# A change to a kernel

A Trainium2 kernel in Tile. Each change is traced through the code before it is run; then its result is given, and at the end why.

## The inputs

From the reference program:

~~~python
kernel_name = 'mk_xattn_ffn_d2_seqx_r8_9b742b'
~~~

The reference program's inputs, by name, type and shape:

~~~text
x: float32 [128, 64, 128]
ctx_1024: float32 [128, 64, 128]
mask_SxS2_ik0: int32 [64, 64]
mask_Bx1x1xS2_if1: int32 [128, 1, 1, 64]
L0_xattn_Wq: float32 [128, 128]
L0_xattn_bq: float32 [128]
L0_xattn_Wk: float32 [128, 128]
L0_xattn_bk: float32 [128]
L0_xattn_Wv: float32 [128, 128]
L0_xattn_bv: float32 [128]
L0_xattn_Wo: float32 [128, 128]
L0_xattn_bo: float32 [128]
L0_ffn_Wr: float32 [8, 128]
L0_ffn_Wqkv: float32 [8, 128, 384]
L0_ffn_Wo: float32 [8, 128, 128]
L1_xattn_sa_wq: float32 [128, 128]
L1_xattn_sa_bq: float32 [128]
L1_xattn_sa_wk: float32 [128, 128]
L1_xattn_sa_bk: float32 [128]
L1_xattn_sa_wv: float32 [128, 128]
L1_xattn_sa_bv: float32 [128]
L1_xattn_sa_wo: float32 [128, 128]
L1_xattn_sa_bo: float32 [128]
L1_xattn_ca_wq: float32 [128, 128]
L1_xattn_ca_bq: float32 [128]
L1_xattn_ca_wk: float32 [128, 128]
L1_xattn_ca_bk: float32 [128]
L1_xattn_ca_wv: float32 [128, 128]
L1_xattn_ca_bv: float32 [128]
L1_xattn_ca_wo: float32 [128, 128]
L1_xattn_ca_bo: float32 [128]
L1_xattn_ff_w1: float32 [128, 512]
L1_xattn_ff_b1: float32 [512]
L1_xattn_ff_w2: float32 [512, 128]
L1_xattn_ff_b2: float32 [128]
L1_xattn_g1: float32 [128]
L1_xattn_b1: float32 [128]
L1_xattn_g2: float32 [128]
L1_xattn_b2: float32 [128]
L1_xattn_g3: float32 [128]
L1_xattn_b3: float32 [128]
L1_ffn_router_w: float32 [16, 128]
L1_ffn_bias: float32 [16]
L1_ffn_gate_w: float32 [16, 128, 128]
L1_ffn_up_w: float32 [16, 128, 128]
L1_ffn_down_w: float32 [16, 128, 128]
L1_ffn_sh_gate_w: float32 [128, 256]
L1_ffn_sh_up_w: float32 [128, 256]
L1_ffn_sh_down_w: float32 [256, 128]
~~~

## The kernel

This version passes the check below. Parts that the changes do not touch are left out, as marked.

~~~python
import math
from contextlib import ExitStack, contextmanager
import numpy as np
import concourse.bass as bass
import concourse.tile as tile
from concourse import mybir
from concourse.masks import make_identity
from concourse._compat import with_exitstack
F32 = mybir.dt.float32
I32 = mybir.dt.int32
AF = mybir.ActivationFunctionType
ALU = mybir.AluOpType
AX = mybir.AxisListType
PSUM = bass.MemoryType.PSUM
DRAM = bass.MemoryType.DRAM
P = 128
S = 64
NB = 8
CH = NB * S
T = CH // P
NH = 16
HD = P // NH
NP = NH // 2
NR = 4
E0 = 8
KT = 8
ROT = 64
E1 = 16
NG, TKG, TOPK = 4, 2, 4
EPG = E1 // NG
NEG = -1.0e30
HUGE = 3.0e38
VECS = [
# ... lines 34 to 38 left out
ROWS = [
# ... lines 40 to 47 left out
C_M4, C_BM, C_RK, C_COS, C_SIN, C_TRI, C_END = 0, 4, 132, 134, 198, 262, 518
# ... lines 49 to 68 left out
class Banks:
    def __init__(self, pool, slots):
        self.tile, self.slots = pool.tile, slots
class Buf:
    def __init__(self, pool, shape, name, tag, slots, dtype, real=None, turn=None):
        self.name, self.turn, self.line = name, turn, False
        self.pool, self.shape, self.tag, self.slots, self.dtype, self.real = pool, shape, tag, slots, dtype, real
        self.writers, self.readers, self.left, self.free_at, self.slot = [], [], 0, 0.0, None
class View:
    def __init__(self, buf, shadow, steps=()):
        self.buf, self.shadow, self.steps = buf, shadow, steps
    def __getitem__(self, k):
        return View(self.buf, self.shadow[k], self.steps + (("__getitem__", (k,), {}),))
    def rearrange(self, pattern, **kw):
        return View(self.buf, rearranged(self.shadow, pattern, **kw), self.steps + (("rearrange", (pattern,), kw),))
    def unsqueeze(self, i):
        return View(self.buf, np.expand_dims(self.shadow, i), self.steps + (("unsqueeze", (i,), {}),))
    def to_broadcast(self, shape):
        return View(self.buf, np.broadcast_to(self.shadow, shape), self.steps + (("to_broadcast", (shape,), {}),))
    def place(self):
        v = self.buf.real
        for name, args, kw in self.steps:
            v = getattr(v, name)(*args, **kw)
        return v
def elements(v):
    shape = v.shadow.shape if isinstance(v, View) else v.shape
    return math.prod(shape[1:])
# ... lines 96 to 99 left out
class Op:
    def __init__(self, n, engine, chunk):
        self.n, self.engine, self.chunk = n, engine, chunk
        self.calls, self.us, self.late, self.mode = [], 0.0, 0.1, None
        self.deps, self.then, self.waits, self.ready, self.start, self.end = set(), [], 0, 0.0, 0.0, 0.0
        self.bufs, self.news, self.line_up, self.done = [], [], [], False
class Plan:
    def __init__(self, tc, window, prompt=(), pace=0):
        self.prompt, self.pace = prompt, pace
        self.tc, self.nc, self.window = tc, tc.nc, window
        self.ops, self.chunk, self.group = [], 0, None
        self.tags, self.turns = {}, {}
        nc = tc.nc
        self.V, self.A, self.G, self.T, self.Y = (
            Recorder(self, e, n) for e, n in ((nc.vector, "V"), (nc.scalar, "A"), (nc.gpsimd, "G"), (nc.tensor, "T"), (nc.sync, "Y"))
        )
    def new(self, pool, shape, name, slots, dtype=F32, tag=None, in_turn=False):
        tag = name if tag is None else tag
        turn = None
        if in_turn:
            turn = self.turns.setdefault(tag, [0, 0])
            turn[0] += 1
            turn = (turn, turn[0])
        return View(Buf(pool, shape, name, tag, slots, dtype, turn=turn), np.broadcast_to(np.int8(0), shape))
    def held(self, tile):
        return View(Buf(None, list(tile.shape), None, None, 0, None, tile), np.broadcast_to(np.int8(0), list(tile.shape)))
    @contextmanager
    def one(self, us=None, line_up=()):
        self.group = []
        yield
        calls, self.group = self.group, None
        op = self._add(calls, us)
        op.line_up = [v.buf for v in line_up]
        for b in op.line_up:
            b.line = True
# ... lines 135 to 140 left out
    def _add(self, calls, us):
        op = Op(len(self.ops), calls[0][0], self.chunk)
        op.calls = calls
# ... lines 144 to 146 left out
        outs, ins = [], []
        for engine, _, method, args, kw in calls:
# ... lines 149 to 179 left out
    def free_slots(self, b):
        return self.tags.setdefault((id(b.pool), b.tag), [0.0] * b.slots)
# ... lines 182 to 186 left out
    def run(self):
# ... lines 188 to 195 left out
        cand = {e: [op for op in ops if not op.waits and op.engine == e] for e in "VAGTY"}
# ... lines 197 to 201 left out
        order, done = [], 0
        while done < len(ops):
            oldest = min(c for c, n in left_of.items() if n)
            best = None
            for e, c in cand.items():
                pick = None
                for op in c:
                    if op.chunk > oldest + self.window:
                        continue
# ... lines 211 to 220 stand in the diff
                        continue
                    if pick is None or t < pick[0] - 0.02 or (t < pick[0] + 0.02 and op.rank < pick[1].rank):
                        pick = (t, op)
# ... lines 224 to 230 stand in the diff
                b.slot = min((s for s in range(b.slots)), key=lambda s: slots[s])
                slots[b.slot] = math.inf
                if b.turn:
                    b.turn[0][1] += 1
                if b.line:
                    lines[b.tag].pop(0)
            for b in op.line_up:
                lines.setdefault(b.tag, []).append(b)
            us = op.us
            if op.engine == "T" and op.mode != mode:
# ... lines 241 to 260 left out
        order.sort(key=lambda op: (op.start, op.n))
# ... lines 262 to 271 left out
class Recorder:
    def __init__(self, plan, eng, name):
        self.plan, self.eng, self.name = plan, eng, name
    def __getattr__(self, method):
        return lambda *args, **kw: self.plan.record(self.name, self.eng, method, args, kw)
def duration(engine, method, out, args, kw):
    n = elements(out)
    if engine == "T":
        if method == "transpose":
            return 0.11, 0.3, (128, False)
        lhsT, rhs = kw["lhsT"], kw["rhs"]
        k, m = (lhsT.shadow if isinstance(lhsT, View) else lhsT).shape[:2]
        one = max(0.00084 * n, 0.00087 * max(m, 64))
# ... lines 285 to 306 stand in the diff
    nc.sync.dma_start(out=cst, in_=a["consts"])
    vec = const.tile([P, len(VECS) + 4], F32, name="vec")
    nc.sync.dma_start(out=vec, in_=a["vecs"])
    col = {n: vec[:, i : i + 1] for i, n in enumerate(VECS)}
    ff_b1 = [vec[:, len(VECS) + i : len(VECS) + i + 1] for i in range(4)]
# ... lines 312 to 315 left out
    nc.scalar.dma_start(out=rows_t, in_=a["rows"].unsqueeze(0).to_broadcast([P, len(ROWS), P]))
    row = {n: rows_t[:, i, :] for i, n in enumerate(ROWS)}
    over_t = lambda r: r.unsqueeze(1).to_broadcast([P, T, P])
    ones = const.tile([P, S], F32, name="ones")
    nc.vector.memset(ones, 1.0)
# ... lines 321 to 337 stand in the diff
            G.tensor_tensor(rs, rs, same(2), ALU.add)
            V.reciprocal(rs, rs)
# ... lines 340 to 359 stand in the diff
            pl.V.tensor_scalar(dst, p, gamma, beta, ALU.mult, ALU.add)
# ... lines 361 to 369 stand in the diff
                nc.gpsimd.memset(t[:S, :, :, HD : HD + 1], 1.0)
                nc.gpsimd.memset(t[S:, :, :, V1 + HD : V1 + HD + 1], 1.0)
            self.v_bd = [pl.held(t) for t in v_bd]
            self.bk = {}
            for w in ("L0_xattn_", "L1_xattn_sa_", "L1_xattn_ca_"):
# ... lines 375 to 381 stand in the diff
            pl, sb, ps = self.pl, self.sb, self.ps
            V, A, G, T_ = pl.V, pl.A, pl.G, pl.T
# ... lines 384 to 390 stand in the diff
                    A.activation(kx[:, h], psk, AF.Identity, bias=self.bk[w][:, h : h + 1], scale=place)
                else:
# ... lines 393 to 399 stand in the diff
            for g in range(2):
                psv = m([P, 4, NP, 2, HD], "psv")
                with pl.one():
                    for j in range(4):
                        b = 4 * g + j
                        for u in range(2):
                            T_.matmul(
                                psv[u * S : (u + 1) * S, j].rearrange("p a h d -> p (a h d)"),
                                lhsT=kvT[:, b * S : (b + 1) * S], rhs=wv, start=True, stop=True,
# ... lines 409 to 422 stand in the diff
                            for g in range(NR):
                                part = slice(32 * g, 32 * g + 32)
                                T_.matmul(
                                    pss[g][j * S : (j + 1) * S, i].rearrange("p h k -> p (h k)"),
                                    lhsT=q[part, b * S : (b + 1) * S], rhs=kx[part, :, b * S : (b + 1) * S],
                                    start=True, stop=True,
                                )
                for g in range(NR):
                    s = sc[g]
# ... lines 432 to 438 stand in the diff
                for hf in range(2):
                    for i in range(2):
                        at = 2 * hf + i
                        with pl.one():
                            for p in range(4):
                                g, h = 2 * hf + p // 2, 2 * (p % 2)
                                T_.transpose(pst[at][:, p], sc[g][:, i, h : h + 2].rearrange("p h k -> p (h k)"), ident)
                        A.activation(e[at], pst[at], AF.Exp)
                        with pl.one():
                            for p in range(4):
                                for j in range(2):
                                    pair = 4 * hf + p
                                    T_.matmul(
                                        pso[j * S : (j + 1) * S, i, 2 * pair : 2 * pair + 2].rearrange("p h d -> p (h d)"),
                                        lhsT=e[at][:, p, j * S : (j + 1) * S], rhs=vb[:, 4 * n + 2 * i + j, pair, :],
                                        start=True, stop=True,
                                    )
                rc = pl.new(sb, [P, 2, NH], "rc", 2)
# ... lines 457 to 463 stand in the diff
                A.activation(aT[:, 2 * n * P : 2 * (n + 1) * P], psa.rearrange("p i f -> p (i f)"), AF.Identity, bias=bv)
            psw = m([P, T, P], "psw")
            with pl.one():
                for t in range(T):
                    T_.matmul(psw[:, t], lhsT=aT[:, t * P : (t + 1) * P], rhs=wo, start=True, stop=True)
            V.tensor_tensor(dst, resid, psw, ALU.add)
    def biases(m, raw):
        nc.vector.tensor_copy(m, raw)
        nc.vector.tensor_scalar(m, m, 0.0, NEG, ALU.is_equal, ALU.mult)
    def query_key_mask(pool, src):
        raw = pool.tile([P, S], I32, name="qk_raw")
        for j in range(2):
            nc.sync.dma_start(out=raw[j * S : (j + 1) * S], in_=src)
# ... lines 477 to 494 stand in the diff
            one, sb = pool("ra1"), pool("ra2")
            ps = banks(pool, a=4, b=4)
            pl = Plan(tc, 3)
            V, A, G, T_ = pl.V, pl.A, pl.G, pl.T
# ... lines 499 to 506 left out
            nc.vector.tensor_copy(spread, ident.unsqueeze(2).to_broadcast([P, P, KT]))
            def route(g):
                z = [normed(pl, xs[2 * g + i], sb) for i in range(2)]
                zT = [turned(pl, t, sb, ps, "b") for t in z]
                psl = pl.new(ps, [P, S], "psl", 4, tag="b")
                with pl.one():
                    for j in range(NS):
                        T_.matmul(
                            psl, lhsT=wr[:, P - E0 - E0 * j : 2 * P - E0 - E0 * j],
                            rhs=zT[j // NB][:, (j % NB) * S : (j % NB + 1) * S], start=j == 0, stop=j == NS - 1,
# ... lines 517 to 519 left out
                A.activation(sig, psl, AF.Sigmoid)
                top = pl.new(sb, [P, KT], "top", 1)
# ... lines 522 to 525 left out
                V.tensor_scalar(taken, left, 0.0, None, ALU.is_lt)
                cum = pl.new(sb, [P, S], "cum", 1)
                V.tensor_tensor_scan(cum, ones[:, :S], taken, 0.0, ALU.mult, ALU.add)
                V.tensor_tensor(rows[:, 0, :], cum, taken, ALU.mult)
                return z, rows
            def slots(t):
                return t.rearrange("p (e b r) -> p b e r", e=E0, b=NB)
            def natural(t):
                return t.rearrange("p (b e r) -> p b e r", e=E0, b=NB)
            xs = [pl.held(t) for t in x]
            na = lambda shape, name: pl.new(ps, shape, name, 4, tag="a")
            nb = lambda shape, name: pl.new(ps, shape, name, 4, tag="b")
            ns = lambda shape, name, n=2: pl.new(sb, shape, name, n)
            for c in range(NCH):
                pl.chunk = c
                if c % 2 == 0:
                    zs, rows = route(c // 2)
                z = zs[c % 2]
                psr = na([P, 4, 2, S], "psr")
# ... lines 545 to 600 left out
                pss, psv = nb([P, 4, P], "ra_pss"), nb([P, 4, P], "ra_psv")
# ... lines 602 to 610 left out
                sc = ns([P, 4, P], "sc")
# ... lines 612 to 622 left out
                pst = nb([P, 4, P], "ra_pst")
# ... lines 624 to 628 left out
                psa = nb([P, CH], "ra_psa")
# ... lines 630 to 641 left out
                with pl.one():
                    for t in range(4):
                        T_.transpose(psy[:, t], xp[:, t * P : (t + 1) * P], ident)
                y = ns([P, 4, P], "y")
                A.copy(y, psy)
                psz = nb([P, T, P], "psz")
                with pl.one():
                    for t in range(4):
                        T_.matmul(
# ... lines 651 to 857 stand in the diff
    p = np.arange(P)
    c[p, C_M4 + p // HD % NR] = 1.0
    same = p[:, None] // KT == p[None, :] // KT
    c[:, C_BM : C_BM + P] = np.where(same & (p[:, None] >= p[None, :]), 0.0, -1.0e30)
# ... lines 862 to 871 left out
def kernel(**inputs):
# ... lines 873 to 876 left out
    n_seq = g["x"].shape[0]
# ... lines 878 to 901 left out
~~~

## The check

Each version is built for the chip and then run in the instruction-level simulator with its race detector on. The run must end, and the outputs must be finite and agree with the reference within bounds. A version can fail by a data race, a semaphore race, a deadlock, NaN or inf, wrong values, a read of memory that it has not written, or a refusal by the build. The simulator fills memory that was never written with NaN and refuses most reads of bytes that still belong to an earlier tile. Tile gives a tile its slot at its first write; tiles of one tag take their slots in the order in which the code first writes them, while other ready work may be reordered; a deadlock over slots is found when the kernel is built.

## Change 1, to the kernel above

~~~diff
--- before.py
+++ after.py
@@ -211,10 +211,12 @@
                     t = max(free[e], op.ready)
                     if op.shares:
                         t = max(t, held_until["G" if e == "V" else "V"])
+                    same = {}
                     for b in op.news:
                         if b.turn and b.turn[1] != b.turn[0][1] + 1 or b.line and (lines.get(b.tag) or [None])[0] is not b:
                             t = math.inf
-                        t = max(t, min(self.free_slots(b)))
+                        t = max(t, sorted(self.free_slots(b))[same.get(b.tag, 0)])
+                        same[b.tag] = same.get(b.tag, 0) + 1
                         if b.tag in self.prompt and t < math.inf and not self.leaves(op, b):
                             t = math.inf
                     if t == math.inf:
@@ -224,7 +226,7 @@
                 if pick and (best is None or pick[0] < best[0]):
                     best = pick
             if best is None:
-                raise ValueError("no order: " + "; ".join(f"{op.engine} {op.calls[0][2]} {[b.tag for b in op.news]}" for c in cand.values() for op in c))
+                raise ValueError("no order: " + "; ".join(f"{op.engine} {op.chunk} {[b.name for b in op.bufs]} {[b.tag for b in op.news]}" for c in cand.values() for op in c if op.chunk <= oldest + self.window))
             t, op = best
             for b in op.news:
                 slots = self.tags[id(b.pool), b.tag]
@@ -285,22 +287,25 @@
         together = (4 if k <= 32 else 2 if k <= 64 else 1) * (2 if m <= 64 else 1)
         return 2 * one / together, 0.3, (min(k, 64) if k <= 32 else 128, m <= 64)
     if engine == "Y":
-        return 0.1, 3.0, None
-    for v in (*args[1:], *kw.values()):
-        if hasattr(v, "shape") or isinstance(v, View):
-            n = max(n, elements(v))
+        return 0.1, 2.5 + n * out.shadow.shape[0] * 5.0e-6 * 4, None
+    ins = [v for v in (*args[1:], *kw.values()) if hasattr(v, "shape") or isinstance(v, View)]
+    n = max([n, *map(elements, ins)])
     if engine == "A":
-        return 0.06 + n * 0.00083, 0.2, None
+        scaled = hasattr(kw.get("scale"), "shape") or isinstance(kw.get("scale"), View)
+        return (0.35 if scaled else 0.06) + n * 0.00083, 0.2, None
     if engine == "V":
-        return 0.06 + n / 960, 0.15, None
-    return (1.0 if kw.get("op") == ALU.pow or ALU.pow in args else 0.1 + n * 0.0019), 0.1, None
+        return 0.06 + n / 960 + (0.12 if method == "tensor_scalar" and len(ins) == 3 and n > P else 0.0), 0.15, None
+    if kw.get("op") == ALU.pow or ALU.pow in args:
+        return 1.0, 0.1, None
+    whole = [v for v in ins if isinstance(v, View) and not any(k[0] == "to_broadcast" for k in v.steps)]
+    return 0.1 + n * (0.0023 if len(whole) > 1 and min(map(elements, whole)) == n else 0.0019), 0.1, None
 @with_exitstack
 def two_layers(ctx: ExitStack, tc: tile.TileContext, a: dict, out: bass.AP):
     nc = tc.nc
     n_seq = a["x"].shape[0]
     NCH = n_seq // NB
     const = ctx.enter_context(tc.tile_pool(name="const", bufs=1))
-    stream = ctx.enter_context(tc.tile_pool(name="stream", bufs=1))
+    kept = ctx.enter_context(tc.tile_pool(name="kept", bufs=1, space=DRAM))
     ident = const.tile([P, P], F32, name="ident")
     make_identity(nc, ident)
     cst = const.tile([P, C_END], F32, name="cst")
@@ -321,17 +326,17 @@
     powers = const.tile([P, 4], F32, name="powers")
     for i, v in enumerate((-0.5, 0.5, 1.0e-5, -1.0)):
         nc.vector.memset(powers[:, i : i + 1], v)
-    x = [stream.tile([P, T, P], F32, name=f"x{c}", tag=f"x{c}") for c in range(NCH)]
-    cT = [stream.tile([P, CH], F32, name=f"cT{c}", tag=f"cT{c}") for c in range(NCH)]
-    def normed(pl, src, sb, affine=False):
+    x_mid = [kept.tile([P, T, P], F32, name=f"xm{c}", tag=f"xm{c}") for c in range(NCH)]
+    c_mid = [kept.tile([P, CH], F32, name=f"cm{c}", tag=f"cm{c}") for c in range(NCH)]
+    def normed(pl, src, sb, affine=False, role="", n=3):
         V, A, G = pl.V, pl.A, pl.G
-        st = pl.new(sb, [P, T, 6], "ln_st", 2)
-        mv = pl.new(sb, [P, T, 2], "ln_mv", 2)
+        st = pl.new(sb, [P, T, 6], "ln_st", 2, tag="ln_st" + role)
+        mv = pl.new(sb, [P, T, 2], "ln_mv", 2, tag="ln_mv" + role)
         for t in range(T):
             V.bn_stats(st[:, t], src[:, t])
         for t in range(T):
             V.bn_aggr(mv[:, t], st[:, t])
-        rs = pl.new(sb, [P, T], "ln_rs", 2)
+        rs = pl.new(sb, [P, T], "ln_rs", 2, tag="ln_rs" + role)
         same = lambda i: powers[:, i : i + 1].to_broadcast([P, T])
         if affine:
             G.tensor_tensor(rs, mv[:, :, 1], same(1), ALU.pow)
@@ -340,20 +345,20 @@
         else:
             G.tensor_tensor(rs, mv[:, :, 1], same(2), ALU.add)
             G.tensor_tensor(rs, rs, same(0), ALU.pow)
-        off = pl.new(sb, [P, T], "ln_off", 2)
+        off = pl.new(sb, [P, T], "ln_off", 2, tag="ln_off" + role)
         G.tensor_tensor(off, mv[:, :, 0], rs, ALU.mult)
         G.tensor_tensor(off, off, same(3), ALU.mult)
-        z = pl.new(sb, [P, T, P], "z", 3)
+        z = pl.new(sb, [P, T, P], "z", n, tag="z" + role)
         for t in range(T):
             A.activation(z[:, t], src[:, t], AF.Identity, bias=off[:, t : t + 1], scale=rs[:, t : t + 1])
         return z
-    def turned(pl, src, sb, ps, tag, gamma=None, beta=None, dst=None, in_turn=False):
-        p = pl.new(ps, [P, CH], "tr_ps", ps.slots[tag], tag=tag, in_turn=in_turn)
+    def turned(pl, src, sb, ps, tag, gamma=None, beta=None, dst=None, role="", n=2):
+        p = pl.new(ps, [P, CH], "tr_ps", ps.slots[tag], tag=tag)
         with pl.one():
             for t in range(T):
                 pl.T.transpose(p[:, t * P : (t + 1) * P], src[:, t], ident)
         if dst is None:
-            dst = pl.new(sb, [P, CH], "zT", 2)
+            dst = pl.new(sb, [P, CH], "zT", n, tag="zT" + role)
         if gamma is None:
             pl.A.copy(dst, p)
         else:
@@ -361,9 +366,9 @@
         return dst
     V1 = HD + 1
     class Attention:
-        def __init__(self, pl, pool, ps, n_v, n_kx):
+        def __init__(self, pl, pool, ps, n_v, n_kx, s, t, o="o"):
             one = pool("at1")
-            self.pl, self.sb, self.ps, self.n_kx = pl, pool("at2"), ps, n_kx
+            self.pl, self.sb, self.ps, self.n_kx, self.s, self.t, self.o = pl, pool("at2"), ps, n_kx, s, t, o
             v_bd = [one.tile([P, NB, NP, 2 * V1], F32, name=f"v_bd{i}", tag=f"v_bd{i}") for i in range(n_v)]
             for t in v_bd:
                 nc.gpsimd.memset(t, 0.0)
@@ -375,7 +380,7 @@
                 self.bk[w] = one.tile([P, NR], F32, name=f"bk{len(self.bk)}", tag=f"bk{len(self.bk)}")
                 nc.vector.tensor_scalar(self.bk[w], cst[:, C_M4 : C_M4 + NR], col[w + "bk"], None, ALU.mult)
             self.n = 0
-        def run(self, c, zT, kvT, w, resid, dst, mask=None):
+        def run(self, c, zT, kvT, w, resid, dst, mask=None, role=""):
             names = ("Wq", "Wk", "Wv", "Wo") if w == "L0_xattn_" else ("wq", "wk", "wv", "wo")
             wq, wk, wv, wo = (mat[w + n] for n in names)
             bq, bk, bv = (col[f"{w}b{n}"] for n in "qkv")
@@ -384,7 +389,7 @@
             m = lambda shape, name: pl.new(ps, shape, name, ps.slots["m"], tag="m")
             psk = m([P, CH], "psk")
             T_.matmul(psk, lhsT=wk, rhs=kvT, start=True, stop=True)
-            kx = pl.new(sb, [P, NR, CH], "kx", self.n_kx)
+            kx = pl.new(sb, [P, NR, CH], "kx", self.n_kx, tag="kx" + role)
             for h in range(NR):
                 place = cst[:, C_M4 + h : C_M4 + h + 1]
                 if h < 2:
@@ -393,7 +398,7 @@
                     V.tensor_scalar(kx[:, h], psk, bk, place, ALU.add, ALU.mult)
             psq = m([P, CH], "psq")
             T_.matmul(psq, lhsT=wq, rhs=zT, start=True, stop=True)
-            q = pl.new(sb, [P, CH], "q", self.n_kx)
+            q = pl.new(sb, [P, CH], "q", self.n_kx, tag="q" + role)
             V.tensor_scalar(q, psq, bq, 1.0 / math.sqrt(HD), ALU.add, ALU.mult)
             vb = self.v_bd[self.n % len(self.v_bd)]
             self.n += 1
@@ -409,14 +414,14 @@
                             )
                 A.copy(vb[:S, 4 * g : 4 * g + 4, :, 0:HD], psv[:S, :, :, 0, :])
                 A.copy(vb[S:, 4 * g : 4 * g + 4, :, V1 : V1 + HD], psv[S:, :, :, 1, :])
-            aT = pl.new(sb, [P, CH], "aT", 3)
+            aT = pl.new(sb, [P, CH], "aT", self.n_kx, tag="aT" + role)
             for n in range(2):
-                pss = [pl.new(ps, [P, 2, NR, S], f"s{g}", 1) for g in range(NR)]
+                pss = [pl.new(ps, [P, 2, NR, S], "pss", ps.slots[g], tag=g) for g in self.s]
                 sc = [pl.new(sb, [P, 2, NR, S], "sc", 8) for g in range(NR)]
-                pst = [pl.new(ps, [P, 4, P], "pst", 2, tag="t") for i in range(4)]
+                pst = [pl.new(ps, [P, 4, P], "pst", ps.slots[self.t], tag=self.t) for i in range(4)]
                 e = [pl.new(sb, [P, 4, P], "e", 4) for i in range(4)]
-                pso = pl.new(ps, [P, 2, NH, V1], "pso", 1, tag="o")
-                with pl.one(line_up=[*sc, *pst, *e, pso]):
+                pso = pl.new(ps, [P, 2, NH, V1], "pso", ps.slots[self.o], tag=self.o)
+                with pl.one(line_up=[*sc, pso, *pst, *e]):
                     for i in range(2):
                         for j in range(2):
                             b = 4 * n + 2 * i + j
@@ -432,7 +437,7 @@
                     if mask is None:
                         A.copy(s, pss[g])
                     else:
-                        V.tensor_tensor(s, pss[g], mask(4 * c + 2 * n), ALU.add)
+                        V.tensor_tensor(s, pss[g], mask(2 * n), ALU.add)
                     mx = pl.new(sb, [P, 2, NR], "mx", 4)
                     V.tensor_reduce(mx, s, AX.X, ALU.max)
                     G.tensor_tensor(s, s, mx.unsqueeze(3).to_broadcast([P, 2, NR, S]), ALU.subtract)
@@ -457,7 +462,7 @@
                 V.reciprocal(rc, pso[:, :, :, HD])
                 at = pl.new(sb, [P, 2, NH, HD], "at", 2)
                 V.tensor_tensor(at, pso[:, :, :, 0:HD], rc.unsqueeze(3).to_broadcast([P, 2, NH, HD]), ALU.mult)
-                psa = pl.new(ps, [P, 2, P], "psa", 2, tag="t")
+                psa = pl.new(ps, [P, 2, P], "psa", ps.slots[self.t], tag=self.t)
                 with pl.one():
                     for i in range(2):
                         T_.transpose(psa[:, i], at[:, i].rearrange("p h d -> p (h d)"), ident)
@@ -477,18 +482,16 @@
         m = pool.tile([P, S], F32, name="qk_m")
         biases(m, raw)
         return lambda t: m.unsqueeze(1).unsqueeze(1).to_broadcast([P, 2, NR, S])
-    def key_mask(pool, src):
-        m = pool.tile([P, n_seq // 2, S], F32, name="k_m")
-        with tc.tile_pool(name="k_raw", bufs=1) as tmp:
-            raw = tmp.tile([P, n_seq // 2, S], I32, name="k_raw")
-            two = src.rearrange("(t j) k -> j t k", j=2)
-            for j in range(2):
-                nc.sync.dma_start(
-                    out=raw[j * S : (j + 1) * S], in_=two[j].unsqueeze(0).to_broadcast([S, n_seq // 2, S])
-                )
-            biases(m, raw)
+    def key_mask(pl, sb, c, src):
+        raw = pl.new(sb, [P, T, S], "k_raw", 1, dtype=I32)
+        two = src[c * NB : (c + 1) * NB].rearrange("(t j) k -> j t k", j=2)
+        for j in range(2):
+            pl.Y.dma_start(out=raw[j * S : (j + 1) * S], in_=two[j].unsqueeze(0).to_broadcast([S, T, S]))
+        m = pl.new(sb, [P, T, S], "k_m", 2, in_turn=True)
+        pl.V.tensor_copy(m, raw)
+        pl.V.tensor_scalar(m, m, 0.0, NEG, ALU.is_equal, ALU.mult)
         return lambda t: m[:, t : t + 2].unsqueeze(2).to_broadcast([P, 2, NR, S])
-    def routed_attention():
+    def routed_attention(x):
         NS = 2 * NB
         with ExitStack() as st:
             pool = lambda name, bufs=1, **kw: st.enter_context(tc.tile_pool(name=name, bufs=bufs, **kw))
@@ -651,207 +654,215 @@
                             psz[:, t], lhsT=gated[:, t].rearrange("p u s -> p (u s)"), rhs=y[:, t], start=True, stop=True
                         )
                 V.tensor_tensor(xs[c], xs[c], psz, ALU.add)
+                pl.Y.dma_start(out=pl.held(x_mid[c]), in_=xs[c])
             pl.run()
-    def decoder():
+    def second_layer():
         with ExitStack() as st:
             pool = lambda name, bufs=1, **kw: st.enter_context(tc.tile_pool(name=name, bufs=bufs, **kw))
-            one, sb = pool("de1"), pool("de2")
-            ps = banks(pool, s0=1, s1=1, s2=1, s3=1, t=2, o=1, m=1)
-            pl = Plan(tc, 4, prompt="m", pace=20)
-            w1 = one.tile([P, 4, P], F32, name="w1")
-            nc.sync.dma_start(out=w1, in_=a["L1_xattn_ff_w1"].rearrange("i (f o) -> i f o", f=4))
-            w2 = one.tile([P, 4, P], F32, name="w2")
-            nc.scalar.dma_start(out=w2, in_=a["L1_xattn_ff_w2"].rearrange("(f i) o -> i f o", f=4))
-            shift = one.tile([P, 2, P], F32, name="shift")
-            nc.vector.tensor_tensor(shift[:, 0], row["L1_xattn_b1"], row["L1_xattn_ca_bo"], ALU.add)
-            nc.vector.tensor_tensor(shift[:, 1], row["L1_xattn_b2"], row["L1_xattn_ff_b2"], ALU.add)
-            qk = query_key_mask(one, a["mask_SxS2_ik0"])
-            km = key_mask(one, a["mask_Bx1x1xS2_if1"])
-            attend = Attention(pl, pool, ps, 3, 3)
-            xs, cs = [pl.held(t) for t in x], [pl.held(t) for t in cT]
-            def moved(zn, gamma, shift):
-                r = pl.new(sb, [P, T, P], "r", 4)
-                pl.G.tensor_tensor(r, zn, over_t(gamma), ALU.mult)
-                pl.G.tensor_tensor(r, r, over_t(shift), ALU.add)
-                return r
+            one, sb, dram = pool("la1"), pool("la2"), pool("la_d", space=DRAM)
+            ps = banks(pool, a=4, m=3, y=1)
+            pl = Plan(tc, 5, prompt="m", pace=20)
+            decoder = decoder_block(pl, pool, one, sb, ps)
+            experts = expert_layer(pl, one, sb, dram, ps)
             for c in range(NCH):
                 pl.chunk = c
-                z = normed(pl, xs[c], sb)
-                zT = turned(pl, z, sb, ps, "m")
-                r = pl.new(sb, [P, T, P], "r", 4)
-                pl.G.tensor_tensor(r, z, over_t(row["L1_xattn_sa_bo"]), ALU.add)
-                attend.run(c, zT, zT, "L1_xattn_sa_", r, r, qk)
-                z = normed(pl, r, sb, affine=True)
-                zT = turned(pl, z, sb, ps, "m", col["L1_xattn_g1"], col["L1_xattn_b1"])
-                r = moved(z, row["L1_xattn_g1"], shift[:, 0])
-                attend.run(c, zT, cs[c], "L1_xattn_ca_", r, r, km)
-                z = normed(pl, r, sb, affine=True)
-                zT = turned(pl, z, sb, ps, "m", col["L1_xattn_g2"], col["L1_xattn_b2"])
-                r = moved(z, row["L1_xattn_g2"], shift[:, 1])
-                h = []
-                for f in range(4):
-                    ph = pl.new(ps, [P, CH], "ph", 1, tag="m")
-                    pl.T.matmul(ph, lhsT=w1[:, f], rhs=zT, start=True, stop=True)
-                    h.append(pl.new(sb, [P, CH], "h", 6))
-                    pl.A.activation(h[f], ph, AF.Relu, bias=ff_b1[f])
-                po = pl.new(ps, [P, T, P], "po", 1, tag="m")
-                with pl.one():
-                    for t in range(T):
-                        for f in range(4):
-                            pl.T.matmul(po[:, t], lhsT=h[f][:, t * P : (t + 1) * P], rhs=w2[:, f], start=f == 0, stop=f == 3)
-                pl.V.tensor_tensor(r, r, po, ALU.add)
-                r = moved(normed(pl, r, sb, affine=True), row["L1_xattn_g3"], row["L1_xattn_b3"])
-                pl.G.tensor_tensor(xs[c], xs[c], r, ALU.add)
+                x = pl.new(sb, [P, T, P], "x", 5)
+                pl.Y.dma_start(out=x, in_=pl.held(x_mid[c]))
+                cT = pl.new(sb, [P, CH], "cT", 3)
+                pl.Y.dma_start(out=cT, in_=pl.held(c_mid[c]))
+                decoder(c, x, cT)
+                experts(c, x)
             pl.run()
-    def experts():
-        with ExitStack() as st:
-            pool = lambda name, bufs=1, **kw: st.enter_context(tc.tile_pool(name=name, bufs=bufs, **kw))
-            one = pool("mo1", 1)
-            wg = one.tile([P, E1 + 2, P], F32, name="wg")
-            wu = one.tile([P, E1 + 2, P], F32, name="wu")
-            wd = one.tile([P, E1 + 2, P], F32, name="wd")
-            nc.sync.dma_start(out=wg[:, :E1], in_=a["L1_ffn_gate_w"].rearrange("e d f -> d e f"))
-            nc.scalar.dma_start(out=wu[:, :E1], in_=a["L1_ffn_up_w"].rearrange("e d f -> d e f"))
-            nc.sync.dma_start(out=wd[:, :E1], in_=a["L1_ffn_down_w"].rearrange("e f d -> f e d"))
-            nc.sync.dma_start(out=wg[:, E1:], in_=a["L1_ffn_sh_gate_w"].rearrange("d (u f) -> d u f", u=2))
-            nc.scalar.dma_start(out=wu[:, E1:], in_=a["L1_ffn_sh_up_w"].rearrange("d (u f) -> d u f", u=2))
-            nc.sync.dma_start(out=wd[:, E1:], in_=a["L1_ffn_sh_down_w"].rearrange("(u f) d -> f u d", u=2))
-            rw = one.tile([P, E1], F32, name="rw")
-            nc.sync.dma_start(out=rw, in_=a["L1_ffn_router_wT"])
-            bias = one.tile([P, E1], F32, name="r_bias")
-            nc.sync.dma_start(out=bias, in_=a["L1_ffn_bias"].unsqueeze(0).to_broadcast([P, E1]))
-            tri = cst[:, C_TRI : C_TRI + E1 * E1].rearrange("p (i j) -> p i j", i=E1)
-            sb, dram = pool("mo2"), pool("mo_d", space=DRAM)
-            ps = banks(pool, h=2, u=2, y=1, m=2, pt=1)
-            pl = Plan(tc, 3)
-            V, A, G, T_ = pl.V, pl.A, pl.G, pl.T
-            def rank(v, n, name):
-                dims = [P, T, n, n]
-                other, own = v.unsqueeze(2).to_broadcast(dims), v.unsqueeze(3).to_broadcast(dims)
-                gt = pl.new(sb, dims, f"{name}_gt", 2)
-                eq = pl.new(sb, dims, f"{name}_eq", 2)
-                V.tensor_tensor(gt, other, own, ALU.is_gt)
-                V.tensor_tensor(eq, other, own, ALU.is_equal)
-                G.tensor_tensor(eq, eq, tri[:, :n, :n].unsqueeze(1).to_broadcast(dims), ALU.mult)
-                V.tensor_tensor(gt, gt, eq, ALU.add)
-                r = pl.new(sb, [P, T, n], f"{name}_r", 2)
-                V.tensor_reduce(r, gt, AX.X, ALU.add)
-                return r
-            def route(z):
-                psl = pl.new(ps, [P, T, E1], "r_psl", 2, tag="m", in_turn=True)
+    def decoder_block(pl, pool, one, sb, ps):
+        w1 = one.tile([P, 4, P], F32, name="w1")
+        nc.sync.dma_start(out=w1, in_=a["L1_xattn_ff_w1"].rearrange("i (f o) -> i f o", f=4))
+        w2 = one.tile([P, 4, P], F32, name="w2")
+        nc.scalar.dma_start(out=w2, in_=a["L1_xattn_ff_w2"].rearrange("(f i) o -> i f o", f=4))
+        shift = one.tile([P, 2, P], F32, name="shift")
+        nc.vector.tensor_tensor(shift[:, 0], row["L1_xattn_b1"], row["L1_xattn_ca_bo"], ALU.add)
+        nc.vector.tensor_tensor(shift[:, 1], row["L1_xattn_b2"], row["L1_xattn_ff_b2"], ALU.add)
+        qk = query_key_mask(one, a["mask_SxS2_ik0"])
+        attend = Attention(pl, pool, ps, 2, 1, ("a",) * NR, "m", "a")
+        def moved(zn, gamma, shift, role):
+            r = pl.new(sb, [P, T, P], "r", 1, tag="r" + role)
+            pl.G.tensor_tensor(r, zn, over_t(gamma), ALU.mult)
+            pl.G.tensor_tensor(r, r, over_t(shift), ALU.add)
+            return r
+        def run(c, x, cT):
+            z = normed(pl, x, sb, role="0", n=1)
+            zT = turned(pl, z, sb, ps, "m", role="0", n=1)
+            r = pl.new(sb, [P, T, P], "r", 2, tag="r0")
+            pl.G.tensor_tensor(r, z, over_t(row["L1_xattn_sa_bo"]), ALU.add)
+            attend.run(c, zT, zT, "L1_xattn_sa_", r, r, qk, "0")
+            z = normed(pl, r, sb, affine=True, role="1", n=1)
+            zT = turned(pl, z, sb, ps, "m", col["L1_xattn_g1"], col["L1_xattn_b1"], role="1", n=1)
+            r = moved(z, row["L1_xattn_g1"], shift[:, 0], "1")
+            km = key_mask(pl, sb, c, a["mask_Bx1x1xS2_if1"])
+            attend.run(c, zT, cT, "L1_xattn_ca_", r, r, km, "1")
+            z = normed(pl, r, sb, affine=True, role="2", n=1)
+            zT = turned(pl, z, sb, ps, "m", col["L1_xattn_g2"], col["L1_xattn_b2"], role="2", n=1)
+            r = moved(z, row["L1_xattn_g2"], shift[:, 1], "2")
+            h = []
+            for f in range(4):
+                ph = pl.new(ps, [P, CH], "ph", 2, tag="m")
+                pl.T.matmul(ph, lhsT=w1[:, f], rhs=zT, start=True, stop=True)
+                h.append(pl.new(sb, [P, CH], "h", 1, tag=f"h{f}"))
+                pl.A.activation(h[f], ph, AF.Relu, bias=ff_b1[f])
+            po = pl.new(ps, [P, T, P], "po", 2, tag="m")
+            with pl.one():
+                for t in range(T):
+                    for f in range(4):
+                        pl.T.matmul(po[:, t], lhsT=h[f][:, t * P : (t + 1) * P], rhs=w2[:, f], start=f == 0, stop=f == 3)
+            pl.V.tensor_tensor(r, r, po, ALU.add)
+            r = moved(normed(pl, r, sb, affine=True, role="3", n=1), row["L1_xattn_g3"], row["L1_xattn_b3"], "3")
+            pl.G.tensor_tensor(x, x, r, ALU.add)
+        return run
+    def expert_layer(pl, one, sb, dram, ps):
+        wg = one.tile([P, E1 + 2, P], F32, name="wg")
+        wu = one.tile([P, E1 + 2, P], F32, name="wu")
+        wd = one.tile([P, E1 + 2, P], F32, name="wd")
+        nc.sync.dma_start(out=wg[:, :E1], in_=a["L1_ffn_gate_w"].rearrange("e d f -> d e f"))
+        nc.scalar.dma_start(out=wu[:, :E1], in_=a["L1_ffn_up_w"].rearrange("e d f -> d e f"))
+        nc.sync.dma_start(out=wd[:, :E1], in_=a["L1_ffn_down_w"].rearrange("e f d -> f e d"))
+        nc.sync.dma_start(out=wg[:, E1:], in_=a["L1_ffn_sh_gate_w"].rearrange("d (u f) -> d u f", u=2))
+        nc.scalar.dma_start(out=wu[:, E1:], in_=a["L1_ffn_sh_up_w"].rearrange("d (u f) -> d u f", u=2))
+        nc.sync.dma_start(out=wd[:, E1:], in_=a["L1_ffn_sh_down_w"].rearrange("(u f) d -> f u d", u=2))
+        rw = one.tile([P, E1], F32, name="rw")
+        nc.sync.dma_start(out=rw, in_=a["L1_ffn_router_wT"])
+        bias = one.tile([P, E1], F32, name="r_bias")
+        nc.sync.dma_start(out=bias, in_=a["L1_ffn_bias"].unsqueeze(0).to_broadcast([P, E1]))
+        tri = cst[:, C_TRI : C_TRI + E1 * E1].rearrange("p (i j) -> p i j", i=E1)
+        V, A, G, T_ = pl.V, pl.A, pl.G, pl.T
+        def rank(v, n, name):
+            dims = [P, T, n, n]
+            other, own = v.unsqueeze(2).to_broadcast(dims), v.unsqueeze(3).to_broadcast(dims)
+            gt = pl.new(sb, dims, f"{name}_gt", 2)
+            eq = pl.new(sb, dims, f"{name}_eq", 2)
+            V.tensor_tensor(gt, other, own, ALU.is_gt)
+            V.tensor_tensor(eq, other, own, ALU.is_equal)
+            G.tensor_tensor(eq, eq, tri[:, :n, :n].unsqueeze(1).to_broadcast(dims), ALU.mult)
+            V.tensor_tensor(gt, gt, eq, ALU.add)
+            r = pl.new(sb, [P, T, n], f"{name}_r", 2)
+            V.tensor_reduce(r, gt, AX.X, ALU.add)
+            return r
+        def route(z):
+            psl = pl.new(ps, [P, T, E1], "r_psl", 2, tag="m")
+            with pl.one():
                 for t in range(T):
                     T_.matmul(psl[:, t], lhsT=z[:, t * P : (t + 1) * P], rhs=rw, start=True, stop=True)
-                scores = pl.new(sb, [P, T, E1], "scores", 2)
-                A.activation(scores, psl, AF.Tanh, scale=0.5)
-                V.tensor_scalar(scores, scores, 0.5, 0.5, ALU.mult, ALU.add)
-                s = pl.new(sb, [P, T, E1], "s", 2)
-                V.tensor_tensor(s, scores, bias.unsqueeze(1).to_broadcast([P, T, E1]), ALU.add)
-                sg = s.rearrange("p t (g u v) -> p t g u v", g=NG, u=2)
-                hi = pl.new(sb, [P, T, NG, 2], "hi", 2)
-                lo = pl.new(sb, [P, T, NG, 2], "lo", 2)
-                for u in range(2):
-                    V.tensor_tensor(hi[:, :, :, u], sg[:, :, :, u, 0], sg[:, :, :, u, 1], ALU.max)
-                    V.tensor_tensor(lo[:, :, :, u], sg[:, :, :, u, 0], sg[:, :, :, u, 1], ALU.min)
-                m1 = pl.new(sb, [P, T, NG], "m1", 2)
-                m2 = pl.new(sb, [P, T, NG], "m2", 2)
-                m3 = pl.new(sb, [P, T, NG], "m3", 2)
-                V.tensor_tensor(m1, hi[:, :, :, 0], hi[:, :, :, 1], ALU.max)
-                V.tensor_tensor(m2, hi[:, :, :, 0], hi[:, :, :, 1], ALU.min)
-                V.tensor_tensor(m3, lo[:, :, :, 0], lo[:, :, :, 1], ALU.max)
-                V.tensor_tensor(m2, m2, m3, ALU.max)
-                V.tensor_tensor(m1, m1, m2, ALU.add)
-                keep = rank(m1, NG, "g")
-                V.tensor_scalar(keep, keep, float(TKG), None, ALU.is_lt)
-                off = pl.new(sb, [P, T, NG], "off", 2)
-                V.tensor_scalar(off, keep, 1.0, None, ALU.subtract)
-                wide = [P, T, NG, EPG]
-                mk = pl.new(sb, [P, T, E1], "mk", 2)
-                mkg = mk.rearrange("p t (g j) -> p t g j", g=NG)
-                V.tensor_tensor(
-                    mkg, s.rearrange("p t (g j) -> p t g j", g=NG), keep.unsqueeze(3).to_broadcast(wide), ALU.mult
-                )
-                V.tensor_tensor(mkg, mkg, off.unsqueeze(3).to_broadcast(wide), ALU.add)
-                w = pl.new(sb, [P, T, E1], "w", 2)
-                for t in range(T):
-                    top = pl.new(sb, [P, 8], "top", 4)
-                    V.max(out=top, in_=mk[:, t])
-                    V.memset(top[:, TOPK:], HUGE)
-                    V.match_replace(out=w[:, t], in_to_replace=top, in_values=mk[:, t], imm_value=HUGE)
-                V.tensor_scalar(w, w, HUGE, None, ALU.is_equal)
-                V.tensor_tensor(w, w, scores, ALU.mult)
-                tot = pl.new(sb, [P, T], "tot", 2)
-                V.tensor_reduce(tot, w, AX.X, ALU.add)
-                V.tensor_scalar(tot, tot, 1.0e-20, None, ALU.add)
-                V.reciprocal(tot, tot)
-                V.tensor_scalar(tot, tot, 2.5, None, ALU.mult)
-                V.tensor_tensor(w, w, tot.unsqueeze(2).to_broadcast([P, T, E1]), ALU.mult)
-                psc = pl.new(ps, [E1, CH], "psc", 2, tag="m", in_turn=True)
+            scores = pl.new(sb, [P, T, E1], "scores", 2)
+            A.activation(scores, psl, AF.Tanh, scale=0.5)
+            V.tensor_scalar(scores, scores, 0.5, 0.5, ALU.mult, ALU.add)
+            s = pl.new(sb, [P, T, E1], "s", 2)
+            V.tensor_tensor(s, scores, bias.unsqueeze(1).to_broadcast([P, T, E1]), ALU.add)
+            sg = s.rearrange("p t (g u v) -> p t g u v", g=NG, u=2)
+            hi = pl.new(sb, [P, T, NG, 2], "hi", 2)
+            lo = pl.new(sb, [P, T, NG, 2], "lo", 2)
+            for u in range(2):
+                V.tensor_tensor(hi[:, :, :, u], sg[:, :, :, u, 0], sg[:, :, :, u, 1], ALU.max)
+                V.tensor_tensor(lo[:, :, :, u], sg[:, :, :, u, 0], sg[:, :, :, u, 1], ALU.min)
+            m1 = pl.new(sb, [P, T, NG], "m1", 2)
+            m2 = pl.new(sb, [P, T, NG], "m2", 2)
+            m3 = pl.new(sb, [P, T, NG], "m3", 2)
+            V.tensor_tensor(m1, hi[:, :, :, 0], hi[:, :, :, 1], ALU.max)
+            V.tensor_tensor(m2, hi[:, :, :, 0], hi[:, :, :, 1], ALU.min)
+            V.tensor_tensor(m3, lo[:, :, :, 0], lo[:, :, :, 1], ALU.max)
+            V.tensor_tensor(m2, m2, m3, ALU.max)
+            V.tensor_tensor(m1, m1, m2, ALU.add)
+            keep = rank(m1, NG, "g")
+            V.tensor_scalar(keep, keep, float(TKG), None, ALU.is_lt)
+            off = pl.new(sb, [P, T, NG], "off", 2)
+            V.tensor_scalar(off, keep, 1.0, None, ALU.subtract)
+            wide = [P, T, NG, EPG]
+            mk = pl.new(sb, [P, T, E1], "mk", 2)
+            mkg = mk.rearrange("p t (g j) -> p t g j", g=NG)
+            V.tensor_tensor(
+                mkg, s.rearrange("p t (g j) -> p t g j", g=NG), keep.unsqueeze(3).to_broadcast(wide), ALU.mult
+            )
+            V.tensor_tensor(mkg, mkg, off.unsqueeze(3).to_broadcast(wide), ALU.add)
+            w = pl.new(sb, [P, T, E1], "w", 2)
+            for t in range(T):
+                top = pl.new(sb, [P, 8], "top", 4)
+                V.max(out=top, in_=mk[:, t])
+                V.memset(top[:, TOPK:], HUGE)
+                V.match_replace(out=w[:, t], in_to_replace=top, in_values=mk[:, t], imm_value=HUGE)
+            V.tensor_scalar(w, w, HUGE, None, ALU.is_equal)
+            V.tensor_tensor(w, w, scores, ALU.mult)
+            tot = pl.new(sb, [P, T], "tot", 2)
+            V.tensor_reduce(tot, w, AX.X, ALU.add)
+            V.tensor_scalar(tot, tot, 1.0e-20, None, ALU.add)
+            V.reciprocal(tot, tot)
+            V.tensor_scalar(tot, tot, 2.5, None, ALU.mult)
+            V.tensor_tensor(w, w, tot.unsqueeze(2).to_broadcast([P, T, E1]), ALU.mult)
+            psc = pl.new(ps, [E1, CH], "psc", 2, tag="m")
+            with pl.one():
                 for t in range(T):
                     T_.transpose(psc[:, t * P : (t + 1) * P], w[:, t], ident)
-                comb = pl.new(sb, [E1, CH], "comb", 2)
-                V.tensor_copy(comb, psc)
-                flat = pl.new(dram, [E1, CH], "comb_d", 2)
-                pl.Y.dma_start(out=flat, in_=comb)
-                all_w = []
-                for i in range(0, E1, 4):
-                    t = pl.new(sb, [P, 4, CH], "all_w", 6)
-                    pl.Y.dma_start(out=t, in_=flat[i : i + 4].unsqueeze(0).to_broadcast([P, 4, CH]))
-                    all_w += [t[:, k] for k in range(4)]
-                return all_w
-            xs = [pl.held(t) for t in x]
-            for c in range(NCH):
-                pl.chunk = c
-                zT = turned(pl, normed(pl, xs[c], sb), sb, ps, "m", in_turn=True)
-                all_w = route(zT)
-                py = pl.new(ps, [P, CH], "y", 1)
-                for e in range(E1 + 2):
-                    ph = pl.new(ps, [P, CH], "h", 2, in_turn=True)
-                    T_.matmul(ph, lhsT=wg[:, e], rhs=zT, start=True, stop=True)
-                    pu = pl.new(ps, [P, CH], "u", 2, in_turn=True)
-                    T_.matmul(pu, lhsT=wu[:, e], rhs=zT, start=True, stop=True)
-                    g = pl.new(sb, [P, CH], "mo_g", 4, in_turn=True)
-                    A.activation(g, ph, AF.Silu)
-                    if e < E1:
-                        G.tensor_tensor(g, g, all_w[e], ALU.mult)
-                    act = pl.new(sb, [P, CH], "mo_a", 3, in_turn=True)
-                    V.tensor_tensor(act, g, pu, ALU.mult)
-                    T_.matmul(py, lhsT=wd[:, e], rhs=act, start=e == 0, stop=e == E1 + 1)
-                yT = pl.new(sb, [P, CH], "yT", 2)
-                A.copy(yT, py)
-                pt = pl.new(ps, [P, T, P], "pt", 1)
-                with pl.one():
-                    for t in range(T):
-                        T_.transpose(pt[:, t], yT[:, t * P : (t + 1) * P], ident)
-                V.tensor_tensor(xs[c], xs[c], pt, ALU.add)
-                pl.Y.dma_start(out=pl.held(tokens(out, c)), in_=xs[c])
-            pl.run()
+            comb = pl.new(sb, [E1, CH], "comb", 1)
+            V.tensor_copy(comb, psc)
+            flat = pl.new(dram, [E1, CH], "comb_d", 2)
+            pl.Y.dma_start(out=flat, in_=comb)
+            all_w = []
+            for i in range(0, E1, 2):
+                t = pl.new(sb, [P, 2, CH], "all_w", 5)
+                pl.Y.dma_start(out=t, in_=flat[i : i + 2].unsqueeze(0).to_broadcast([P, 2, CH]))
+                all_w += [t[:, k] for k in range(2)]
+            return all_w
+        def run(c, x):
+            zT = turned(pl, normed(pl, x, sb, role="4", n=1), sb, ps, "m", role="4")
+            all_w = route(zT)
+            py = pl.new(ps, [P, CH], "y", 1)
+            for e in range(E1 + 2):
+                ph = pl.new(ps, [P, CH], "gate", 2, tag="m")
+                T_.matmul(ph, lhsT=wg[:, e], rhs=zT, start=True, stop=True)
+                pu = pl.new(ps, [P, CH], "up", 2, tag="m")
+                T_.matmul(pu, lhsT=wu[:, e], rhs=zT, start=True, stop=True)
+                g = pl.new(sb, [P, CH], "mo_g", 3, in_turn=True)
+                A.activation(g, ph, AF.Silu)
+                if e < E1:
+                    G.tensor_tensor(g, g, all_w[e], ALU.mult)
+                act = pl.new(sb, [P, CH], "mo_a", 3, in_turn=True)
+                V.tensor_tensor(act, g, pu, ALU.mult)
+                T_.matmul(py, lhsT=wd[:, e], rhs=act, start=e == 0, stop=e == E1 + 1)
+            yT = pl.new(sb, [P, CH], "yT", 1)
+            A.copy(yT, py)
+            pt = pl.new(ps, [P, T, P], "pt", 2, tag="m")
+            with pl.one():
+                for t in range(T):
+                    T_.transpose(pt[:, t], yT[:, t * P : (t + 1) * P], ident)
+            V.tensor_tensor(x, x, pt, ALU.add)
+            pl.Y.dma_start(out=pl.held(tokens(out, c)), in_=x)
+        return run
     def banks(pool, **slots):
         ps = pool("banks", space=PSUM)
         return Banks(ps, slots)
     def tokens(t, c):
         return t[c * NB : (c + 1) * NB].rearrange("(t u) s d -> (u s) t d", u=2)
-    def cross_attention():
+    def cross_attention(x):
         with ExitStack() as st:
             pool = lambda name, bufs=1, **kw: st.enter_context(tc.tile_pool(name=name, bufs=bufs, **kw))
             sb = pool("xa2")
             ps = banks(pool, s0=1, s1=1, s2=1, s3=1, t=2, o=1, m=1)
             pl = Plan(tc, 4, prompt="m", pace=6)
-            attend = Attention(pl, pool, ps, 3, 3)
-            xs, cs = [pl.held(t) for t in x], [pl.held(t) for t in cT]
+            attend = Attention(pl, pool, ps, 3, 3, ("s0", "s1", "s2", "s3"), "t")
+            xs = [pl.held(t) for t in x]
             for c in range(NCH):
                 pl.chunk = c
                 pl.Y.dma_start(out=xs[c], in_=tokens(a["x"], c))
                 t = pl.new(sb, [P, T, P], "ld", 3)
                 pl.Y.dma_start(out=t, in_=tokens(a["ctx_1024"], c))
-                turned(pl, t, None, ps, "m", dst=cs[c])
+                cT = pl.new(sb, [P, CH], "cT", 4)
+                turned(pl, t, None, ps, "m", dst=cT)
+                pl.Y.dma_start(out=pl.held(c_mid[c]), in_=cT)
                 zT = turned(pl, normed(pl, xs[c], sb), sb, ps, "m")
                 pl.G.tensor_tensor(xs[c], xs[c], over_t(row["L0_xattn_bo"]), ALU.add)
-                attend.run(c, zT, cs[c], "L0_xattn_", xs[c], xs[c])
+                attend.run(c, zT, cT, "L0_xattn_", xs[c], xs[c])
             pl.run()
-    cross_attention()
-    routed_attention()
-    decoder()
-    experts()
+    with tc.tile_pool(name="stream", bufs=1) as stream:
+        x = [stream.tile([P, T, P], F32, name=f"x{c}", tag=f"x{c}") for c in range(NCH)]
+        cross_attention(x)
+        routed_attention(x)
+    second_layer()
 def _constants():
     import numpy as np
     c = np.zeros((P, C_END), np.float32)
~~~

### Trace

1. Hunks in order.
- Planner: an op creating several buffers of one tag now needs that many free slots. The "no order" message and `duration` change.
- A DRAM pool `kept` holds `x_mid` and `c_mid`. `stream` moves to a scope around the first two phases.
- `normed` and `turned` take `role` and a slot count.
- `Attention` takes its PSUM tags as arguments. `kx`, `q` and `aT` are tagged by role, and `pso` moves within `line_up`.
- `key_mask` is per chunk, with `k_raw` (1) and `k_m` (2).
- Decoder and experts share one plan with `banks(pool, a=4, m=3, y=1)`, `x` (5) and `cT` (3). Gate, up, `pt`, `ph` and `po` use tag `m`, with a slot count of 2.
- `cross_attention` writes `cT` to DRAM, and `routed_attention` writes `x`.

2. PSUM: `a` 4, `m` 3 and `y` 1 make 8 banks. `pss` is 2·4·64·4 = 2048 B and `pst` 4·128·4 = 2048 B. `pso` is 2·16·9·4 = 1152 B, and `psc` is 2048 B on 16 partitions. Each fits one bank.

3. SBUF in the second layer, in KiB.
- `la1`: w1 2, w2 2, shift 1, masks 0.5, wg/wu/wd 27, router 0.13: 32.6.
- `at1`: two `v_bd` of 8·8·18·4 = 4608 B, 9216 B in all, plus `bk`: 9.1.
- `la2`, large: x 10, cT 6, z 10, zT 10, r 10, k_raw/k_m 3, h 8, comb 2, all_w 20, mo_g 6, mo_a 6, yT 2: 93. Small: norms about 1.9, routing about 4.3. Together 99.2.
- `at2`: kx 16, q 4, aT 4, sc 16, e 8, at 2, rc/mx 0.4: 50.4.
- Constants: ident 512 B, cst 2072 B, twelve used matrices 6144 B, ten used rows 5120 B, small ones about 400 B: about 13.9. The tables `VECS` and `ROWS` are left out, so this is a reading from use.

In bytes this is about 33,400 + 9,300 + 101,600 + 51,600 + 14,250 = 210,150, against the roughly 208 KiB (212,992 B) that the Trainium skill's SBUF page calls usable. It fits by under 3 KiB, with the unseen constants as the uncertainty.

4. Is every DRAM byte written before its read? `pl.Y.dma_start(out=pl.held(c_mid[c]), in_=cT)` covers every c after `turned(... dst=cT)`. `pl.Y.dma_start(out=pl.held(x_mid[c]), in_=xs[c])` follows the last add of each chunk. The loads use the same tiles and full shapes [P,T,P] and [P,CH]. The skill's DMA page says queue order does not order two DMAs, so a semaphore must; `x_mid` and `c_mid` are pool tiles, and Tile tracks their write-to-read edge. Closed.

5. Does the end of `stream` expose live x tiles? Second-layer tiles may take those addresses while the last `x_mid` stores run. The stores are accesses of the stream tiles, and a release depends on all accessors. Closed.

6. Mask indices: for chunk c, `src[c*8:(c+1)*8]` viewed as (t j) gives four t. `mask(2 * n)` asks for m[:, 0:2] and m[:, 2:4], the old global 4c+2n minus 4c. `qk` ignores t. `k_raw` is I32, as before, and each half of 64 partitions is loaded. Values agree.

7. Four `pss` tiles in tag `a`: with free times [0,0,0,inf], the old `min` would have admitted an op needing four. Now `sorted(...)[3]` is inf and it waits. Assignment sets each chosen slot to inf before the next, so slots 0 to 3 are distinct. Closed.

8. Can `pss` fill `a` and starve `pso`? Blocks 1 and 2 drain into eight `sc` slots. If block 3 reused the `sc` slots of block 1 and block 4 then wrote its four `pss` before `pso` of block 1, it would need `sc`, which needs `pst`, `e` and then `pso` of block 1, which needs `a`. `b.line` covers `pso` but not `pss`. Blocks 3 and 4 are chunk 1, role 0: their `kx0` has one slot, free only after block 2's scores, then needs four large writes plus `q`. That delay usually lets block 1 reach `pso`, but nothing printed forbids the bad order. The rank and `late` lines are left out. This stays open as a possibility.

9. Tag `m` has mixed slot counts. `free_slots` does `setdefault(..., [0.0] * b.slots)`. The first candidate is `psk` of the cross-attention with 3, so the list has three entries. For `gate`, `up`, `ph`, `po`, `psl`, `psc` and `pt`, `b.slot = min((s for s in range(b.slots)), ...)` looks only at slots 0 and 1. With times [inf, inf, 0], the readiness test sees 0 and admits the op, yet the slot chosen is 0, still occupied. The planner can thus oversubscribe. Does that corrupt? Tile itself gives slots at first write and waits for release, so bytes stay safe; only a cycle would hurt.

10. Could a cycle form from that? `up` of a chunk waits for `act`, whose `g` needs `all_w`, which comes through `psl` and `psc`, also in `m`. Were three such tiles written ahead of `psc`, the build would find a deadlock. The gate is `if b.tag in self.prompt ... and not self.leaves(op, b)`: `m` is in `prompt`, and by its name and use the test admits a tile only if it can leave. Its body is left out. Ordinary expert trips e=0, 8, 17 drain gate by ScalarE and up by VectorE with no new `m` tile; e=16 and 17 skip `all_w`. Other PSUM users of `m` (psk, psq, psv, pst among them) leave into SBUF likewise.

11. `all_w`: eight tiles of two experts over five slots. Tile 5 waits for experts 0 and 1, whose products come from tile 0. `in_turn` on `mo_g` and `mo_a` keeps expert order. `h0` to `h3`, one slot each, free after `po`, already grouped. `x` holds 5 chunks; the sixth load waits for the first output store. `cT` order follows the chunks. None closes a loop.

12. Accumulation: `po` accumulates f=0..3 per t with the start flag on f=0, each t completing before the next in the same bank. `py` owns bank `y` alone across 18 experts, so no other group clears its bits. `psz`-style groups are unchanged.

13. `duration` changes only estimates, which set the planned order. `out.shadow` needs a View, and every Y destination is a `new` or `held` View. No operand changes engine into PSUM from GpSimd: `G` ops read r, z, g, all_w and others, all in SBUF.

14. Weighing: values, DRAM hand-over and space hold. The riskiest new access is the `m` bank shared by the expert and decoder tiles, held safe by Tile's slot release and by the prompt test. A slot deadlock there or in `a` is possible but not shown on the printed lines, so the forecast is a pass with deadlock as the main alternative.

Verdict before the run: it passes the check (chance of passing: 66 in 100).

### Result

The version deadlocked.

~~~text
DeadlockException: Deadlock detected!
Tile all_w_12497 (needed by I-12498, InstDMACopy from kernel.py::269) is waiting for a slot of tag 'all_w.1' of pool 'la2' (bufs=1); all of that tag's slots are held by all_w_12075.
Tile po_12415 (needed by I-12416, InstMatmult from kernel.py::269) is waiting for a slot of tag 'm.0' of pool 'banks' (bufs=1); all of that tag's slots are held by gate_12357.
If the tiles on a line above must be live at the same time, raise bufs= for their tag or give some of them another tag.
  line 909, in kernel: with tile.TileContext(nc) as tc:
~~~

## Trying a fix

Step 9 found the fault and step 10 its cycle. The free third entry of `m` admits `po_12415`, but `range(b.slots)` with 2 puts it in `m.0`, still held by `gate_12357`. All seven declarations of 2 must use `ps.slots["m"]`, so readiness and choice count the same slots.

~~~diff
--- before.py
+++ after.py
@@ -705,9 +705,9 @@
             h = []
             for f in range(4):
-                ph = pl.new(ps, [P, CH], "ph", 2, tag="m")
+                ph = pl.new(ps, [P, CH], "ph", ps.slots["m"], tag="m")
                 pl.T.matmul(ph, lhsT=w1[:, f], rhs=zT, start=True, stop=True)
                 h.append(pl.new(sb, [P, CH], "h", 1, tag=f"h{f}"))
                 pl.A.activation(h[f], ph, AF.Relu, bias=ff_b1[f])
-            po = pl.new(ps, [P, T, P], "po", 2, tag="m")
+            po = pl.new(ps, [P, T, P], "po", ps.slots["m"], tag="m")
             with pl.one():
                 for t in range(T):
@@ -747,5 +747,5 @@
             return r
         def route(z):
-            psl = pl.new(ps, [P, T, E1], "r_psl", 2, tag="m")
+            psl = pl.new(ps, [P, T, E1], "r_psl", ps.slots["m"], tag="m")
             with pl.one():
                 for t in range(T):
@@ -795,5 +795,5 @@
             V.tensor_scalar(tot, tot, 2.5, None, ALU.mult)
             V.tensor_tensor(w, w, tot.unsqueeze(2).to_broadcast([P, T, E1]), ALU.mult)
-            psc = pl.new(ps, [E1, CH], "psc", 2, tag="m")
+            psc = pl.new(ps, [E1, CH], "psc", ps.slots["m"], tag="m")
             with pl.one():
                 for t in range(T):
@@ -814,7 +814,7 @@
             py = pl.new(ps, [P, CH], "y", 1)
             for e in range(E1 + 2):
-                ph = pl.new(ps, [P, CH], "gate", 2, tag="m")
+                ph = pl.new(ps, [P, CH], "gate", ps.slots["m"], tag="m")
                 T_.matmul(ph, lhsT=wg[:, e], rhs=zT, start=True, stop=True)
-                pu = pl.new(ps, [P, CH], "up", 2, tag="m")
+                pu = pl.new(ps, [P, CH], "up", ps.slots["m"], tag="m")
                 T_.matmul(pu, lhsT=wu[:, e], rhs=zT, start=True, stop=True)
                 g = pl.new(sb, [P, CH], "mo_g", 3, in_turn=True)
@@ -827,5 +827,5 @@
             yT = pl.new(sb, [P, CH], "yT", 1)
             A.copy(yT, py)
-            pt = pl.new(ps, [P, T, P], "pt", 2, tag="m")
+            pt = pl.new(ps, [P, T, P], "pt", ps.slots["m"], tag="m")
             with pl.one():
                 for t in range(T):
~~~

Every tile of `m` now chooses among the same three slots that its readiness test reads, so a free third slot no longer sends it to an occupied one. The PSUM total stays at eight banks, since `m.2` was already in use. The planned order changes, so the starvation of `pso` in `a` from step 8 could show as "no order", and the SBUF margin is thin. A pass is more likely than either. Chance of passing: 77 in 100.

The patched version passed the check.

The pass confirms that the seven counts cure the fault for the check; the patched version was not run on a chip. It adds no order beyond the slots and gives up no printed part of the change. "must use" is too strong: picking over the whole list would also serve, and `range(b.slots)` remains a place to mend. Step 10 did not find "its cycle": it supposed three tiles ahead of `psc`. No hunk was tested alone.

## Why change 1 failed

A planner's readiness test and its pick have to range over the same slots. The tests read the list that the tag's first asker made, while the pick trusts each tile's own count. Before change 1 the printed counts for shared PSUM tags matched their `banks` call: `ph` and `po` 1 with `m=1`, `r_psl` and `psc` 2 with `m=2`. The third bank of `m` broke that. The message names two waits, on `m.0` and on `all_w.1`; the accesses that join them into a cycle are not printed, so those links are inferred.

On a chip. The build stops while the instructions are being ordered, so no program exists and nothing reaches a chip.

The trace in hindsight. Step 9 had the fault, down to the [inf, inf, 0] case, then set it aside: "Tile itself gives slots at first write and waits for release, so bytes stay safe; only a cycle would hurt". That wait is what can become a deadlock when the plan was ordered as though the bank were free. The printed `slots[b.slot] = math.inf` on an entry already inf shows that the plan no longer models the banks.

Step 10 looked for three stuck tiles of `m` and trusted the `prompt` test. One tile placed on one held slot can suffice, and the `leaves` test sits in the admission loop, before `b.slot` is chosen. Step 11's "None closes a loop" took `all_w` and the other SBUF tags one at a time, without the wrong order from step 9. Step 14 calls the `m` bank "held safe by Tile's slot release and by the prompt test", though neither makes the pick agree with the test. It also calls a deadlock there "not shown on the printed lines", although the printed pick that step 9 quotes already shows the fault that can lead to one.

Step 8's concern about `a` is not what the message names, and the patched version passes with `a=4` and `line_up` as they were.

To carry over. When tiles with different declared slot counts are moved onto one tag of a hand-written planner, compare the list the readiness test reads with the range the slot is picked from. A pick that returns an occupied slot can end in a deadlock, even though Tile protects the bytes.
